# Emission plan of the AdaLN attention and MoE kernel: top-k routing step split into four Vector-engine pieces, gate broadcast and several side tasks moved in time

A Trainium2 kernel in raw Bass, reviewed for correctness before it was run.

## The reference

~~~python
import numpy as np
import jax
import jax.numpy as jnp
def _softmax(x, axis=-1):
    return jax.nn.softmax(x, axis=axis)
def _gelu(x):
    return jax.nn.gelu(x, approximate=True)
def _silu(x):
    return jax.nn.silu(x)
def _sigmoid(x):
    return jax.nn.sigmoid(x)
def _layernorm(x, axis=-1, eps=1e-05):
    m = jnp.mean(x, axis=axis, keepdims=True)
    v = jnp.var(x, axis=axis, keepdims=True)
    return (x - m) / jnp.sqrt(v + eps)
def _scatter_add(tgt, idx, src, axis=0):
    return tgt.at[idx].add(src)
def _segment_sum(src, seg, n):
    return jax.ops.segment_sum(src, seg, n)
kernel_name = 'mk_adaln_d1_jaxref_r8_cbb38b'
def setup_inputs(seed: int=0):
    np.random.seed(seed)
    _w = jnp.asarray
    def _L0_attn_setup():
        import jax, jax.numpy as jnp
        import numpy as np
        import math
        D = 128
        H = 16
        HEAD_D = D // H
        T = 256
        B = 4
        key = jax.random.key(seed)
        k1, k2, k3 = jax.random.split(key, 3)
        x = jax.random.normal(k1, (B, T, D), dtype=jnp.float32)
        w_attn = jax.random.normal(k2, (D, D + 2 * HEAD_D), dtype=jnp.float32) * (1.0 / math.sqrt(D))
        w_proj = jax.random.normal(k3, (D, D), dtype=jnp.float32) * (1.0 / math.sqrt(D))
        return {'x': x, 'w_attn': w_attn, 'w_proj': w_proj}
    _L0_attn_in = _L0_attn_setup()
    def _L0_ffn_setup():
        import jax, jax.numpy as jnp
        import numpy as np
        B, S, D, H, E, K = (2, 128, 128, 64, 16, 4)
        HS = 2 * H
        def silu(z):
            return z * jax.nn.sigmoid(z)
        key = jax.random.key(seed)
        ks = jax.random.split(key, 8)
        sc = lambda fan_in: 1.0 / np.sqrt(fan_in)
        x = jax.random.normal(ks[0], (B, S, D), jnp.float32)
        gate_w = jax.random.normal(ks[1], (E, D), jnp.float32) * sc(D)
        ws_in = jax.random.normal(ks[2], (D, HS), jnp.float32) * sc(D)
        vs_in = jax.random.normal(ks[3], (D, HS), jnp.float32) * sc(D)
        ws_out = jax.random.normal(ks[4], (HS, D), jnp.float32) * sc(HS)
        e_win = jax.random.normal(ks[5], (E, D, H), jnp.float32) * sc(D)
        e_vin = jax.random.normal(ks[6], (E, D, H), jnp.float32) * sc(D)
        e_wout = jax.random.normal(ks[7], (E, H, D), jnp.float32) * sc(H)
        return {'x': x, 'gate_w': gate_w, 'ws_in': ws_in, 'vs_in': vs_in, 'ws_out': ws_out, 'e_win': e_win, 'e_vin': e_vin, 'e_wout': e_wout}
    _L0_ffn_in = _L0_ffn_setup()
    _L0_c = _w((lambda *s: np.random.randn(*s).astype(np.float32) * 0.05)(2, 128))
    _L0_wmod = _w((lambda *s: np.random.randn(*s).astype(np.float32) * 0.05)(128, 6 * 128) * 128 ** (-0.5))
    _d = {'L0_attn_x': _L0_attn_in['x'], 'L0_attn_w_attn': _L0_attn_in['w_attn'], 'L0_attn_w_proj': _L0_attn_in['w_proj'], 'L0_ffn_gate_w': _L0_ffn_in['gate_w'], 'L0_ffn_ws_in': _L0_ffn_in['ws_in'], 'L0_ffn_vs_in': _L0_ffn_in['vs_in'], 'L0_ffn_ws_out': _L0_ffn_in['ws_out'], 'L0_ffn_e_win': _L0_ffn_in['e_win'], 'L0_ffn_e_vin': _L0_ffn_in['e_vin'], 'L0_ffn_e_wout': _L0_ffn_in['e_wout'], 'L0_c': _L0_c, 'L0_wmod': _L0_wmod}
    _x0 = _d['L0_attn_x']
    _d['L0_attn_x'] = jax.random.normal(jax.random.fold_in(jax.random.key(seed), 1), (2, 1024, 128), dtype=_x0.dtype)
    del _x0
    return _d
def reference(L0_attn_x, L0_attn_w_attn, L0_attn_w_proj, L0_ffn_gate_w, L0_ffn_ws_in, L0_ffn_vs_in, L0_ffn_ws_out, L0_ffn_e_win, L0_ffn_e_vin, L0_ffn_e_wout, L0_c, L0_wmod):
    def _L0_attn_ref(x, w_attn, w_proj):
        import jax, jax.numpy as jnp
        import numpy as np
        import math
        D = 128
        H = 16
        HEAD_D = D // H
        T = 256
        B = 4
        Bv, Tv, _ = x.shape
        qkv = x @ w_attn
        q = qkv[..., :D].reshape(Bv, Tv, H, HEAD_D).transpose(0, 2, 1, 3)
        k = qkv[..., D:D + HEAD_D]
        v = qkv[..., D + HEAD_D:]
        scale = 1.0 / math.sqrt(HEAD_D)
        att = jnp.einsum('bhqd,bkd->bhqk', q, k) * scale
        causal = jnp.tril(jnp.ones((Tv, Tv), dtype=bool))
        att = jnp.where(causal[None, None, :, :], att, -jnp.inf)
        att = jax.nn.softmax(att, axis=-1)
        y = jnp.einsum('bhqk,bkd->bhqd', att, v)
        y = y.transpose(0, 2, 1, 3).reshape(Bv, Tv, D)
        return y @ w_proj
    def _L0_ffn_ref(x, gate_w, ws_in, vs_in, ws_out, e_win, e_vin, e_wout):
        import jax, jax.numpy as jnp
        import numpy as np
        B, S, D, H, E, K = (2, 128, 128, 64, 16, 4)
        HS = 2 * H
        def silu(z):
            return z * jax.nn.sigmoid(z)
        b, s, d = x.shape
        T = b * s
        xf = x.reshape(T, d)
        g = jax.nn.sigmoid(xf @ gate_w.T)
        topv, topi = jax.lax.top_k(g, K)
        wn = topv / jnp.sum(topv, axis=-1, keepdims=True)
        combine = jnp.zeros_like(g).at[jnp.arange(T)[:, None], topi].add(wn)
        hin = jnp.einsum('td,edh->eth', xf, e_win)
        vin = jnp.einsum('td,edh->eth', xf, e_vin)
        h = silu(hin) * vin * combine.T[:, :, None]
        routed = jnp.einsum('eth,ehd->td', h, e_wout)
        shared = silu(xf @ ws_in) * (xf @ vs_in) @ ws_out
        return (shared + routed).reshape(b, s, d)
    x = L0_attn_x
    mod = (_silu(L0_c) @ L0_wmod).reshape(L0_c.shape[0], 6, 1, -1)
    sa, ca, ga, sb, cb, gb = (mod[:, 0], mod[:, 1], mod[:, 2], mod[:, 3], mod[:, 4], mod[:, 5])
    ga = (2 * (ga >= 0) - 1) * jnp.maximum(jnp.abs(ga), 0.25)
    gb = (2 * (gb >= 0) - 1) * jnp.maximum(jnp.abs(gb), 0.25)
    h = _layernorm(x, axis=-1) * (1 + ca) + sa
    x = x + ga * _L0_attn_ref(h, L0_attn_w_attn, L0_attn_w_proj)
    h = _layernorm(x, axis=-1) * (1 + cb) + sb
    x = x + gb * _L0_ffn_ref(h, L0_ffn_gate_w, L0_ffn_ws_in, L0_ffn_vs_in, L0_ffn_ws_out, L0_ffn_e_win, L0_ffn_e_vin, L0_ffn_e_wout)
    return x
_drawn_inputs = setup_inputs
def setup_inputs(seed=0):
    import zlib
    import numpy as np
    out = dict(_drawn_inputs(seed))
    spreads = {}
    factors = {}
    for name, (base, spread) in spreads.items():
        noise = np.random.default_rng([zlib.crc32(name.encode()), seed]).standard_normal(out[name].shape)
        drawn = base * np.exp(spread * noise) if base else spread * noise
        out[name] = jnp.asarray(drawn.astype(out[name].dtype))
    for name, factor in factors.items():
        out[name] = (out[name] * factor).astype(out[name].dtype)
    return out
~~~

## The kernel before

This version passed the check below.

Parts that the change does not touch are left out, as marked.

~~~python
import concourse.bass as bass
from concourse import mybir
from contextlib import ExitStack
def adaln_attention_moe_kernel(nc, x_d, w_attn_d, w_proj_d, gate_d, ws_in_d, vs_in_d, ws_out_d,
                               e_win_d, e_vin_d, e_wout_d, c_d, wmod_d, out_d):
    f32, bf16, f32r = mybir.dt.float32, mybir.dt.bfloat16, mybir.dt.float32r
    ALU, ACT, AX = mybir.AluOpType, mybir.ActivationFunctionType, mybir.AxisListType
    B, T, D = x_d.shape
    P = 128
    HD = (w_attn_d.shape[1] - D) // 2
    H = D // HD
    E, _, F = e_win_d.shape
    TOPK = 4
    TB = T // P
    NU = B * TB
    CH = 4 * P
    NC = B * T // CH
    CB = T // CH
    G = 4
    HG = H // G
    SCALE = float(HD) ** -0.5
    EPS = 1e-5
    LOW = -3.0e38
    NS, NM, NPB = 3, 3, 2
    FC = E * F // P
    EP, ET = FC // 2 + 1, FC // 4 + 1
    EC = P // F
    PRODUCTS = ((0, 2), (0, 1), (1, 1), (0, 0), (1, 0), (2, 0))
    SENDS = sorted(range(len(PRODUCTS)), key=lambda n: PRODUCTS[n][0])
    QROWS = len(PRODUCTS) * HD
    MG = 3
    MROWS = QROWS + 48
    SROWS = MROWS + 2
    LO_ROWS, MID_ROWS = HD, 3 * HD
    Q_MASK = (2.0 ** 51, 1.0, 2.0 ** -51)
    K_MASK = (0.0, -2.0 ** -27, -2.0 ** 24, -2.0 ** 75)
    CHUNKS = [c for half in range(CB) for c in range(half, NC, CB)]
    LAST = CHUNKS[-1]
    order = [u for c in CHUNKS for u in range(4 * c, 4 * c + 4)]
    place = {u: p for p, u in enumerate(order)}
    END = NC
    GROUPS = CHUNKS + [END]
    group = {c: (c, 4 * c, 4) for c in CHUNKS} | {LAST: (LAST, 4 * LAST, 3), END: (LAST, 4 * LAST + 3, 1)}
    turn_of = {c: i for i, c in enumerate(GROUPS)}
    group_of = {u: c for c in GROUPS for u in range(group[c][1], group[c][1] + group[c][2])}
    width = {c: P * group[c][2] for c in GROUPS}
# ... lines 47 to 54 left out
    for u in order:
        t = u % TB
        k0 = CH if t * P >= CH else 0
        if k0:
            jobs += [(u, 1, h, 1, 0, CH, False) for h in range(H)]
        w = (t + 1) * P - k0
        n = CH // w
        jobs += [(u, 0, h, n, k0, w, True) for h in range(0, H, n)]
    last_job = {u: max(j for j in range(len(jobs)) if jobs[j][0] == u) for u in order}
    blocks = [(u, kt, i == 0, i == u % TB) for u in order for i, kt in enumerate([u % TB, *range(u % TB)])]
    first_block = {u: next(n for n, x in enumerate(blocks) if x[0] == u) for u in order}
    last_block = {u: first_block[u] + u % TB for u in order}
    STEP = 0.87
    LEAD = 9
    SPACE = {"shift": 1.3, "oT": 1.7, "yT": 1.2, "proj": 1.4, "h2": 1.6, "route": 1.3, "combT": 1.3, "turn": 1.5, "gates": 1.3,
             "hT": 1.6, "q": 2.6, "k": 2.6, "v": 1.2, "gated": 0.0}
    RANK = ("shift", "gates", "proj", "yT", "oT", "hT", "q", "k", "v", "h2", "route", "combT", "turn", "down")
    plan = []
    side, smalls, vins = [], [], []
    st = dict(now=0.0, step=0, next_vin=0.0, job=0, free=0.0, ffn=0, up=0, h_ready={}, down=None)
    def then(x):
        kind, a = x[0], (*x, None)[1]
        now = st["now"]
        if kind == "split_max":
            smalls.append((now + 1.6, ("shift", a)))
        elif kind == "oT":
            smalls.append((now + 1.9, ("yT", a)))
        elif kind == "yT":
            smalls.append((now + 1.3, ("proj", a)))
        elif kind == "proj":
            c = group_of[a]
            if a == units(c).stop - 1:
                side.append((now + 0.5, ("norm2", c)))
        elif kind == "norm2":
            smalls.append((now + (4.0 if turn_of[a] < 3 else 2.5), ("h2", a)))
        elif kind == "h2" and a != END:
            side.append((now + (1.6 if turn_of[a] < 3 else 0.9), ("h2_split", a)))
            smalls.append((now + 1.6, ("route", a)))
            st["h_ready"][turn_of[a]] = now + (5.0 if turn_of[a] < 3 else 2.5)
        elif kind == "h2":
            plan.extend([("h2_split", a), ("route", a)])
            for f in range(1, FC + 1):
                for q in (side, vins):
                    for y in [y for y in q if y[1] in (("gate", LAST, f), ("vin", LAST, f))]:
                        q.remove(y)
                        plan.append(y[1])
                        if y[1][0] == "gate":
                            vins.append((now, ("vin", LAST, f)))
                        else:
                            plan.append(("down", LAST, f - 1))
            plan.extend([("up_end", 0), ("pick", a), *(("up_end", i) for i in range(1, EP))])
            plan.extend([("down", LAST, FC), ("gated", LAST), ("turn_end", 0), ("turn", LAST)])
            plan.extend([*(("turn_end", i) for i in range(1, ET)), ("down_end",)])
        elif kind == "route":
            side.append((now + 1.4, ("pick", a)))
        elif kind == "pick":
            smalls.append((now + 3.2, ("combT", a)))
        elif kind == "combT":
            side.append((now + 3.6, ("spread", a)))
        elif kind == "norm":
            smalls.append((now + 4.0, ("hT", a)))
        elif kind == "hT":
            smalls.append((now + 1.6, ("q", a)))
        elif kind == "q":
            side.append((now + 1.6, ("q_rest", a)))
            side.extend((now + 2.6 + 2.2 * i, ("q_send", a, n, 0, CH)) for i, n in enumerate(SENDS))
            smalls.append((now + 2.6, ("k", a)))
        elif kind == "k":
            side.append((now + 1.6, ("k_rest", a)))
            side.append((now + 2.6, ("k_mid", a)))
            side.append((now + 5.2, ("k_set", a)))
            smalls.append((now + 2.6, ("v", a)))
        elif kind == "spread":
            for f in range(1, FC + 1):
                side.append((now + (14.0 + 1.9 * f if a != LAST else 10.0 + 1.0 * f), ("gate", a, f)))
        elif kind == "gate":
            vins.append((now + (1.7 if a != LAST else 0.2), ("vin", a, x[2])))
        elif kind == "vin" and a == LAST:
            if x[2]:
                plan.append(("down", LAST, x[2] - 1))
        elif kind == "vin" and x[2] == FC:
            smalls.append((now + 1.0, ("down", a)))
        elif kind == "gated":
            smalls.append((now + 1.0, ("turn", a)))
    def emit(x):
        plan.append(x)
        then(x)
    first_step = [G * first_block[u] for u in order]
    cost = [0.07 + 0.565 * j[3] * j[5] / CH for j in jobs]
    due = []
    for p, u in enumerate(order):
        mine = [j for j in range(len(jobs)) if jobs[j][0] == u]
        spent, total = 0.0, sum(cost[j] for j in mine)
        begin = first_step[p - 1] - LEAD if p else -99
        for j in mine:
            due.append(begin + spent / total * (first_step[p] - LEAD - begin))
            spent += cost[j]
    def maxes():
        if vins and max(vins[0][0], st["next_vin"]) <= st["now"]:
            emit(vins.pop(0)[1])
            st["next_vin"] = st["now"] + (1.7 if plan[-1][1] != LAST else 1.0)
        while st["job"] < len(jobs) and due[st["job"]] <= st["step"]:
            one_max()
    def one_max():
        j = st["job"]
        st["job"] += 1
        plan.append(("max", j))
        if j == last_job[jobs[j][0]]:
            emit(("split_max", jobs[j][0]))
    def others():
        for x in sorted(side):
            if x[0] <= st["now"]:
                side.remove(x)
                emit(x[1])
        if st["down"]:
            c, f = st["down"]
            plan.append(("down", c, f))
            st["down"] = (c, f + 1)
            if f == FC:
                st["down"] = None
                st["free"] = st["now"] + 1.0
                side.append((st["now"] + 0.9, ("gated", c)))
                st["ffn"] += 1
            return
        ripe = sorted((x for x in smalls if x[0] <= st["now"]), key=lambda x: (RANK.index(x[1][0]), x[0]))
        if ripe and st["now"] >= st["free"]:
            x = ripe[0]
            smalls.remove(x)
            if x[1][0] == "down":
                st["down"] = (x[1][1], 0)
                return others()
            emit(x[1])
            st["free"] = st["now"] + SPACE[x[1][0]]
    def step(cost):
        st["now"] += cost
        maxes()
        others()
    c0, c1 = CHUNKS[0], CHUNKS[1]
    plan += [("stats", c0), ("silu",), ("norm", c0), ("warm", 11), ("cond",), ("warm", 2), ("stats", c1), ("norm", c1)]
    plan += [("hT", c0), ("warm", 3), ("q", c0), ("q_rest", c0)]
    plan += [("q_send", c0, n, s0, CH // 2) for s0 in (0, CH // 2) for n in SENDS]
    plan += [("k", c0), ("k_rest", c0), ("k_mid", c0), ("v", c0), ("k_set", c0)]
    side += [(4.0, ("stats", CHUNKS[2])), (6.0, ("stats", CHUNKS[3]))]
    smalls += [(5.0, ("gates",))]
    side += [(8.0, ("norm", CHUNKS[2])), (90.0, ("norm", CHUNKS[3])), (4.0, ("marks", c1)), (13.0, ("fetch",)), (34.0, ("w_split", 0)),
             (38.0, ("w_split", 1)), (41.0, ("w_split", 2)), (44.0, ("marks", CHUNKS[2])), (60.0, ("marks", CHUNKS[3])), (10.0, ("sentinels",))]
    def through_shift(u):
        while st["job"] <= last_job[u]:
            one_max()
        while ("shift", u) not in plan:
            x = next(x for x in smalls if x[1] == ("shift", u))
            smalls.remove(x)
            emit(x[1])
    def max_of(u):
        while st["job"] <= last_job[u]:
            one_max()
    plan += [("loads",), ("hT", c1), ("q", c1), ("q_rest", c1)]
    max_of(order[0])
    plan += [("k", c1), ("k_rest", c1), ("k_mid", c1)]
    while st["job"] <= last_job[order[1]]:
        one_max()
        plan.append(("fill", 2))
    plan += [("v", c1)]
    through_shift(order[0])
    side.extend((1.5 + 2.5 * i, ("q_send", c1, n, 0, CH)) for i, n in enumerate(SENDS))
    for j in range(6):
        one_max()
    plan += [("k_set", c1)]
    for n, (u, kt, first, last) in enumerate(blocks):
        if first:
            through_shift(u)
        k = st["up"]
        if k < NC and st["h_ready"].get(k, 1e9) <= st["now"] and st["ffn"] >= k:
            for f in range(FC + 1):
                plan.append(("hin", CHUNKS[k], f))
                step(0.7)
                if f == 0:
                    vins.append((st["now"] + 2.0, ("vin", CHUNKS[k], 0)))
            st["up"] += 1
        for i, g in enumerate(range(G)):
            if n and i == G - 1:
                plan.append(("pv", n - 1))
                if blocks[n - 1][3]:
                    plan.append(("evac", blocks[n - 1][0]))
                    smalls.append((st["now"] + 1.0, ("oT", blocks[n - 1][0])))
            plan.append(("scores", n, g))
            st["step"] += 1
            step(STEP)
    plan += [("pv", len(blocks) - 1), ("evac", order[-1])]
    smalls.append((st["now"] + 1.0, ("oT", order[-1])))
    while side or smalls or vins or st["down"]:
        step(0.9 if st["down"] else 0.3)
        k = st["up"]
        if k < NC and st["h_ready"].get(k, 1e9) <= st["now"] and st["ffn"] >= k:
            for f in range(FC + 1):
                plan.append(("hin", CHUNKS[k], f))
                step(0.7)
                if f == 0:
                    vins.append((st["now"] + 2.0, ("vin", CHUNKS[k], 0)))
            st["up"] += 1
    kinds = ("cond", "gates", "hT", "q", "k", "v", "shift", "oT", "yT", "proj", "h2", "route", "combT", "turn",
             "down_end")
    early = {"cond": 1, "q": 1, "v": 1}
    start, stop = plan.index(("scores", 0, 0)), plan.index(("evac", order[-1]))
    at, use, uses = {}, {}, [0] * 2
    late = [("oT", order[-1]), ("yT", order[-1]), ("proj", order[-1]), ("h2", END), ("route", END), ("down_end",)]
    for n, x in enumerate(plan):
        if x[0] in kinds or x[0] == "down" and x[2] == 0:
            x = x[:2]
            at[x] = early.get(x[0], 0) if n < start else int(x in late)
            use[x] = uses[at[x]]
            uses[at[x]] += 1
        if n == start:
            early_uses = uses[1]
    in_s = {x: n for n, x in enumerate(x for x in plan if x[0] in ("scores", "hin", "turn_end"))}
    in_m = {x: n for n, x in enumerate(x for x in plan if x[0] in ("max", "vin", "up_end"))}
    gate_no = {x: n for n, x in enumerate(x for x in plan if x[0] == "gate" and x[1] != LAST)}
    norms = [x for x in plan if x[0] in ("norm", "norm2")]
    norm_no = {x: n for n, x in enumerate(norms)}
    q_no = {x[1]: n for n, x in enumerate(x for x in plan if x[0] == "q")}
    stats_no = {x[1]: n for n, x in enumerate(x for x in plan if x[0] == "stats")}
    split_no = {x[1]: n for n, x in enumerate(x for x in plan if x[0] == "split_max")}
    xn_of = {("norm", c): ("hT", c) for c in CHUNKS} | {("norm2", c): ("h2", c) for c in GROUPS}
    ctx = ExitStack()
    with ctx:
        def sb(name, shape, dt):
            return ctx.enter_context(nc.sbuf_tensor(name, shape, dt))
        def sem(name):
            return ctx.enter_context(nc.semaphore(name))
# ... lines 284 to 296 left out
        comb_wide = sb("comb_wide", [P, FC, CH], f32)
        combT = sb("combT", [E, CH], f32)
        wq = sb("wq", [P, D], f32)
        wk = sb("wk", [P, P], f32)
# ... lines 301 to 338 left out
        SENT = E + TOPK
# ... lines 340 to 344 left out
        comb_d = nc.dram_tensor("comb_rows", [NC, E, CH], f32, kind="Internal").ap()
        bank = [ctx.enter_context(nc.psum_tensor(f"bank{i}", [P, CH], f32)) for i in range(8)]
# ... lines 347 to 387 left out
        def _(sp):
# ... lines 389 to 400 left out
            for x in plan:
                kind = x[0]
                if kind == "q_send":
# ... lines 404 to 409 left out
                    sp.dma_start(qa[HD * n:HD * (n + 1), b, :, t0:t0 + w],
                                 qp[i][:, q_no[c] % 2, s0:s0 + w]).then_inc(q_in_rest if s0 else q_in[c], 16)
                elif kind == "loads":
                    for c in CHUNKS[2:]:
# ... lines 414 to 432 left out
                elif kind == "combT":
                    c = x[1]
                    sp.wait_ge(small_read[at[x]], use[x] + 1)
                    sp.dma_start(comb_d[c, :, 0:width[c]], combT[:, 0:width[c]]).then_inc(comb_out[c], 16)
                elif kind == "spread":
                    c = x[1]
# ... lines 439 to 454 left out
        def _(gp):
            steps = [0]
            def own(ins):
                steps[0] += 1
                ins.then_inc(pool, 1)
                gp.wait_ge(pool, steps[0])
            def split(hi, lo, whole, done):
                own(gp.tensor_copy(hi, whole))
                gp.tensor_tensor(lo, whole, hi, ALU.subtract).then_inc(done, 1)
            gp.iota(rowno[:, :], pattern=[[0, 1]], base=0, channel_multiplier=1,
                    allow_small_or_imprecise_dtypes=True).then_inc(rows_ready, 1)
# ... lines 466 to 472 left out
            for i in range(MG):
                own(gp.affine_select(out=q_mark[:, :], in_=q_mark[:, :], compare_op=ALU.not_equal, fill=Q_MASK[i],
                                     base=MG * QROWS - i, pattern=[[1, P]], channel_multiplier=-MG))
            gp.tensor_copy(q_marks[:, :, :], q_mark[:, :].unsqueeze(1).broadcast_to([P, 4, P])).then_inc(q_marked, 1)
            own(gp.memset(k_mark[:, :], K_MASK[MG]))
            for i in range(MG, 0, -1):
# ... lines 479 to 483 left out
            for x in plan:
                kind = x[0]
                if kind in ("norm", "norm2"):
# ... lines 487 to 490 left out
                    else:
                        us = units(c)
                        gp.wait_ge(x1_stats, place[us.stop - 1] + 1)
                    own(gp.tensor_scalar(rstd[:, us], mv[:, us, 1], EPS, None, ALU.add))
                    gp.tensor_tensor(rstd[:, us], rstd[:, us], neg_half[:, 0:us.stop - us.start], ALU.pow).then_inc(rstd_ready, 1)
                    k = norm_no[x]
                    if x not in (("norm", c0), ("norm", c1), ("norm2", LAST), ("norm2", END)):
# ... lines 498 to 512 left out
                elif kind == "cond":
# ... lines 514 to 518 left out
                    own(gp.tensor_scalar(gs[:, 0, :], gs[:, 0, :], 0.25, None, ALU.max))
                    gp.tensor_tensor(gs[:, 0, :], gs[:, 0, :], gs[:, 1, :], ALU.mult).then_inc(gs_ready, 1)
                elif kind == "gates":
                    gp.wait_ge(small_read[at[x]], use[x] + 1)
# ... lines 523 to 529 left out
                    gp.tensor_tensor(w_projg[:, :, :], gw[:, 0, 0:B, :], w_proj[:, :].unsqueeze(1).broadcast_to([P, B, D]),
                                     ALU.mult).then_inc(projg_ready, 1)
                elif kind == "q_rest" and x[1] != c0:
                    c = x[1]
# ... lines 534 to 538 left out
                elif kind == "k_mid" and x[1] != c0:
                    c = x[1]
                    gp.wait_ge(k_mid, q_no[c] + 1)
                    gp.wait_ge(k_done, q_no[c])
                    gp.tensor_tensor(k_all[:, :], k_rest[:, :], k_mid_part[:, :], ALU.subtract).then_inc(k_left, 1)
                elif kind == "sentinels":
                    own(gp.memset(eg[:, :, E:SENT], -1.0))
                    for i in range(1, TOPK):
                        ins = gp.memset(eg[:, :, E + i:E + i + 1], -1.0 - i)
                    ins.then_inc(sent_ready, 1)
                elif kind == "w_split":
                    i = x[1]
# ... lines 551 to 564 left out
                elif kind == "gate" and x[1] != LAST:
                    c, f = x[1:]
                    gp.wait_ge(comb_in[c], 32)
                    gp.wait_ge(s_read, in_s["hin", c, f] + 1)
                    gp.tensor_tensor(sl[:, f, :], sl[:, f, :], comb_wide[:, f - 1, :], ALU.mult).then_inc(gated_up, 1)
        @block.scalar
        def _(act):
            act.dma_start(cT[:, :], c_d.rearrange("b d -> d b"), allow_slow_non_contiguous=True).then_inc(c_in, 16)
            act.dma_start(wmod[:, :, :], wmod_d.rearrange("k (j d) -> k j d", j=6)).then_inc(wmod_in, 16)
            for x in plan:
# ... lines 575 to 590 left out
                elif kind == "q":
# ... lines 592 to 594 left out
                    if k >= 2:
                        act.wait_ge(q_in[CHUNKS[k - 2]], len(PRODUCTS) * 16)
                        act.wait_ge(q_in_rest, len(PRODUCTS) * 16)
                    act.activation(qp[0][:, k % 2, :], small[at[x]][:, :], ACT.Copy).then_inc(q_hi, 1)
                elif kind == "k":
# ... lines 600 to 603 left out
                    if k:
                        act.wait_ge(small_read[at["k", CHUNKS[k - 1]]], use["k", CHUNKS[k - 1]] + 1)
                    act.activation(k_hi_part[:, :], small[at[x]][:, :], ACT.Copy, scale=has_mid[:, :]).then_inc(k_hi, 1)
                elif kind == "k_mid":
# ... lines 608 to 610 left out
                    if k:
                        act.wait_ge(k_left, k)
                    act.activation(k_mid_part[:, :], k_rest[:, :], ACT.Copy, scale=has_lo[:, :]).then_inc(k_mid, 1)
                elif kind == "shift":
                    u = x[1]
# ... lines 616 to 630 left out
                elif kind == "up_end":
                    i = x[1]
                    fs = slice(2 * i, min(2 * i + 2, FC + 1))
                    act.wait_ge(m_ready, in_m[x] + 1)
                    act.activation(up_end[:, fs, :], end_bank(x)[:, :, 0, :], ACT.Silu).then_inc(end_silu, 1)
                elif kind == "turn_end":
                    fs = slice(4 * x[1], min(4 * x[1] + 4, FC + 1))
# ... lines 638 to 660 left out
                elif kind == "combT":
                    c = x[1]
                    act.wait_ge(small_ready[at[x]], use[x] + 1)
                    if turn_of[c]:
                        act.wait_ge(comb_out[GROUPS[turn_of[c] - 1]], 16)
                    act.activation(combT[:, 0:width[c]], small[at[x]][0:E, 0:width[c]], ACT.Copy).then_inc(small_read[at[x]], 1)
                elif kind == "gated":
                    c = x[1]
# ... lines 669 to 673 left out
        def _(v):
            steps = [0]
            def own(ins):
                steps[0] += 1
                ins.then_inc(dve, 1)
                v.wait_ge(dve, steps[0])
            for x in plan:
                kind = x[0]
                if kind == "stats":
                    c = x[1]
                    v.wait_ge(x_in[c], 16)
                    for u in range(4 * c, 4 * c + 4):
                        steps[0] += 1
                        v.bn_stats(stat6[:, u, :], xs[:, u, :]).then_inc(dve, 1)
                    v.wait_ge(dve, steps[0])
                    for u in range(4 * c, 4 * c + 4):
                        ins = v.bn_aggr(mv[:, u, :], stat6[:, u, :])
# ... lines 691 to 709 left out
                elif kind == "cond":
# ... lines 711 to 718 left out
                    own(v.tensor_copy(mod[:, :, :], small[at[x]][:, 0:6 * B].rearrange("p (j b) -> p j b", b=B)))
                    v.tensor_scalar(mod[:, 1, :], mod[:, 1, :], 1.0, None, ALU.add).then_inc(small_read[at[x]], 1)
                    v.wait_ge(rows_ready, 1)
                    v.tensor_scalar(has_mid[:, :], rowno[:, :], float(MID_ROWS), None, ALU.is_lt)
                    v.tensor_scalar(has_lo[:, :], rowno[:, :], float(LO_ROWS), None, ALU.is_lt)
                    v.tensor_scalar(is_one[:, :], rowno[:, :], float(MROWS), None, ALU.is_ge).then_inc(rows_ready, 1)
                elif kind == "gates":
                    v.wait_ge(small_ready[at[x]], use[x] + 1)
# ... lines 727 to 729 left out
                elif kind == "q_rest":
# ... lines 731 to 734 left out
                    if k:
                        v.wait_ge(q_parts, k)
                        v.wait_ge(k_left, k)
                    v.tensor_tensor(q_left[:, :], small[at[q]][:, :], qp[0][:, k % 2, :], ALU.subtract
                                    ).then_inc(small_read[at[q]], 1)
                    if c == c0:
                        v.wait_ge(small_read[at[q]], use[q] + 1)
                        own(v.tensor_copy(qp[1][:, k % 2, :], q_left[:, :]))
                        v.tensor_tensor(qp[2][:, k % 2, :], q_left[:, :], qp[1][:, k % 2, :], ALU.subtract
                                        ).then_inc(q_parts, 1)
                elif kind == "k_rest":
                    c = x[1]
                    k = q_no[c]
                    v.wait_ge(k_hi, k + 1)
                    v.wait_ge(q_parts, k + 1)
                    v.scalar_tensor_tensor(k_rest[:, :], small[at["k", c]][:, :], is_one[:, :], k_hi_part[:, :],
                                           ALU.add, ALU.subtract).then_inc(small_read[at["k", c]], 1)
                elif kind == "k_mid" and x[1] == c0:
                    v.wait_ge(k_mid, 1)
                    v.tensor_tensor(k_all[:, :], k_rest[:, :], k_mid_part[:, :], ALU.subtract).then_inc(k_left, 1)
                elif kind == "k_set":
                    c = x[1]
# ... lines 757 to 760 left out
                elif kind == "v":
# ... lines 762 to 764 left out
                    v.tensor_copy(va[:, 4 * c:4 * c + 4, 0:HD], small[at[x]][:, 0:4 * HD].rearrange("p (t d) -> p t d", d=HD)
                                  ).then_inc(small_read[at[x]], 1)
                elif kind == "max":
                    u, part, h, n, k0, w, m = jobs[x[1]]
                    k = in_m[x]
                    v.wait_ge(m_ready, k + 1)
                    if x[1] and jobs[x[1] - 1][0] != u and place[u] >= 2:
                        v.wait_ge(max_split, place[u] - 1)
                    v.tensor_reduce(mn[:, place[u] % 2, part, h:h + n],
                                    m_bank[k % NM][:, 0:n * w].rearrange("p (n w) -> p n w", w=w), AX.X, ALU.max, negate=True
                                    ).then_inc(m_read, 1)
                elif kind == "split_max":
                    u = x[1]
                    s = place[u] % 2
                    v.wait_ge(m_read, in_m["max", last_job[u]] + 1)
                    if u % TB * P >= CH:
                        own(v.tensor_tensor(mn[:, s, 0, :], mn[:, s, 0, :], mn[:, s, 1, :], ALU.min))
                    whole = mn[:, s, 0, :]
                    if place[u] >= 2:
                        before = ("shift", order[place[u] - 2])
                        v.wait_ge(small_ready[at[before]], use[before] + 1)
                    own(v.tensor_copy(shift[:, s, 0, :], whole))
                    v.tensor_tensor(shift[:, s, 1, :], whole, shift[:, s, 0, :], ALU.subtract).then_inc(max_split, 1)
                elif kind == "oT":
                    u = x[1]
                    p = place[u] % 2
                    v.wait_ge(small_ready[at[x]], use[x] + 1)
                    o = small[at[x]][:, :].rearrange("p (h g c) -> p h g c", h=HG, g=G)
                    r = rec[:, p, :].rearrange("p (h g) -> p h g", h=HG)
                    own(v.reciprocal(r, o[:, :, :, HD]))
                    if place[u] >= 2:
                        before = ("yT", order[place[u] - 2])
                        v.wait_ge(small_ready[at[before]], use[before] + 1)
                    v.tensor_tensor(y[:, p, :].rearrange("p (g h d) -> p h g d", h=HG, g=G), o[:, :, :, 0:HD],
                                    r.unsqueeze(3).broadcast_to([P, HG, G, HD]), ALU.mult).then_inc(small_read[at[x]], 1)
                elif kind == "proj":
                    u = x[1]
                    v.wait_ge(small_ready[at[x]], use[x] + 1)
                    v.tensor_tensor(xs[:, u, :], xs[:, u, :], small[at[x]][:, 0:D], ALU.add).then_inc(small_read[at[x]], 1)
                    v.wait_ge(small_read[at[x]], use[x] + 1)
                    own(v.bn_stats(stat6[:, u, :], xs[:, u, :]))
                    v.bn_aggr(mv[:, u, :], stat6[:, u, :]).then_inc(x1_stats, 1)
                elif kind == "h2_split" and turn_of[x[1]] >= 3:
                    c = x[1]
                    k = turn_of[c] % 2
                    v.wait_ge(small_read[at["h2", c]], use["h2", c] + 1)
                    v.wait_ge(m_ready, in_m["vin", GROUPS[turn_of[c] - 2], FC] + 1)
                    whole, w = hT[:, group[c][0], cols(c)], width[c]
                    own(v.tensor_copy(hT_parts[:, k, 0, 0:w], whole))
                    v.tensor_tensor(hT_parts[:, k, 1, 0:w], whole, hT_parts[:, k, 0, 0:w], ALU.subtract).then_inc(h2_last, 1)
                elif kind == "pick":
                    c = x[1]
                    us, n = units(c), group[c][2]
                    r = ("route", c)
                    v.wait_ge(small_read[at[r]], use[r] + 1)
                    v.wait_ge(sent_ready, 1)
                    own(v.tensor_scalar(eg[:, us, 0:E], eg[:, us, 0:E], 1.0, None, ALU.add))
                    own(v.reciprocal(eg[:, us, 0:E], eg[:, us, 0:E]))
                    for i in range(n):
                        steps[0] += 1
                        v.max(top[:, i, :], eg[:, us.start + i, 0:E]).then_inc(dve, 1)
                    v.wait_ge(dve, steps[0])
                    own(v.tensor_copy(top[:, 0:n, TOPK:8], eg[:, us, E:SENT]))
                    for i in range(n):
                        steps[0] += 1
                        v.match_replace(out=rest[:, i, :], in_to_replace=top[:, i, :], in_values=eg[:, us.start + i, :],
                                        imm_value=0.0).then_inc(dve, 1)
                    own(v.tensor_reduce(tsum[:, 0, 0:n], top[:, 0:n, 0:TOPK], AX.X, ALU.add))
                    own(v.reciprocal(tsum[:, 1, 0:n], tsum[:, 0, 0:n]))
                    own(v.tensor_tensor(rest[:, 0:n, 0:E], eg[:, us, 0:E], rest[:, 0:n, 0:E], ALU.subtract))
                    v.tensor_tensor(eg[:, us, 0:E], rest[:, 0:n, 0:E], tsum[:, 1, 0:n].unsqueeze(2).broadcast_to([P, n, E]),
                                    ALU.mult).then_inc(share_ready, 1)
                elif kind == "gate" and x[1] == LAST:
                    c, f = x[1:]
                    v.wait_ge(comb_in[c], 32)
                    v.wait_ge(s_read, in_s["hin", c, f] + 1)
                    v.tensor_tensor(sl[:, f, 0:width[c]], sl[:, f, 0:width[c]], comb_wide[:, f - 1, 0:width[c]], ALU.mult
                                    ).then_inc(gated_last, 1)
                elif kind == "up_end":
                    i = x[1]
                    fs = slice(2 * i, min(2 * i + 2, FC + 1))
                    v.wait_ge(end_silu, i + 1)
                    v.tensor_tensor(up_end[:, fs, :], up_end[:, fs, :], end_bank(x)[:, :, 1, :], ALU.mult).then_inc(m_read, 1)
                elif kind == "turn_end":
                    i = x[1]
                    fs = slice(max(4 * i, 1), min(4 * i + 4, FC + 1))
                    e0, e1 = EC * (fs.start - 1), EC * (fs.stop - 1)
                    v.wait_ge(share_ready, turn_of[END] + 1)
                    v.wait_ge(m_read, in_m["up_end", (fs.stop - 1) // 2] + 1)
                    part = up_end[:, fs, :].rearrange("p f (s m) -> p (f s) m", m=F)
                    v.tensor_tensor(part, part, eg[:, units(END).start, e0:e1].unsqueeze(2).broadcast_to([P, e1 - e0, F]),
                                    ALU.mult).then_inc(end_mixed, 1)
                elif kind == "down_end":
                    u = units(END).start
                    v.wait_ge(small_ready[at[x]], use[x] + 1)
                    v.wait_ge(gb_ready, 1)
                    own(v.tensor_tensor(out_end, small[at[x]][:, 0:D], gb_wide[:, :], ALU.mult))
                    v.tensor_tensor(xs[:, u, :], xs[:, u, :], out_end, ALU.add).then_inc(small_read[at[x]], 1)
                elif kind == "vin":
                    c, f = x[1:]
                    k = in_m[x]
                    if f == 0:
                        v.wait_ge(s_read, in_s["hin", c, f] + 1)
                    elif c == LAST:
                        v.wait_ge(gated_last, f)
                    else:
                        v.wait_ge(gated_up, gate_no["gate", c, f] + 1)
                    v.wait_ge(m_ready, k + 1)
                    w = width[c]
                    v.tensor_tensor(sl[:, f, 0:w], sl[:, f, 0:w], m_bank[k % NM][:, 0:w], ALU.mult).then_inc(m_read, 1)
                elif kind == "turn":
                    c = x[1]
                    v.wait_ge(small_ready[at[x]], use[x] + 1)
                    v.tensor_tensor(xs[:, units(c), :], small[at[x]][:, 0:width[c]].rearrange("p (t d) -> p t d", d=D),
                                    xs[:, units(c), :], ALU.add).then_inc(small_read[at[x]], 1)
        @block.tensor
        def _(pe):
# ... lines 882 to 886 left out
            PARTS = ((0, 0), (1, 0), (0, 1))
            pe.wait_ge(consts, 1)
            for x in plan:
# ... lines 890 to 896 left out
                elif kind == "cond":
# ... lines 898 to 902 left out
                    ins.then_inc(small_ready[at[x]], 1)
                elif kind == "gates":
                    small_free(x)
                    for b in range(B):
# ... lines 907 to 911 left out
                elif kind in ("hT", "h2"):
                    c = x[1]
                    k = norm_no[("norm" if kind == "hT" else "norm2"), c]
                    pe.wait_ge(xn_ready, k + 1)
                    small_free(x)
                    for i in range(4 if kind == "hT" else group[c][2]):
                        ins = pe.transpose(small[at[x]][:, i * P:(i + 1) * P], xn[:, k % 2, i, :], ident[:, :])
                    ins.then_inc(small_ready[at[x]], 1)
# ... lines 920 to 1070 left out
                elif kind == "route":
                    c = x[1]
                    pe.wait_ge(small_read[at["gates",]], use["gates",] + 1)
                    pe.wait_ge(small_read[at["h2", c]], use["h2", c] + 1)
                    small_free(x)
# ... lines 1076 to 1079 left out
                elif kind == "combT":
                    c = x[1]
                    pe.wait_ge(share_ready, turn_of[c] + 1)
                    small_free(x)
                    for i in range(group[c][2]):
# ... lines 1085 to 1093 left out
_INS = ["L0_attn_x", "L0_attn_w_attn", "L0_attn_w_proj", "L0_ffn_gate_w", "L0_ffn_ws_in", "L0_ffn_vs_in",
        "L0_ffn_ws_out", "L0_ffn_e_win", "L0_ffn_e_vin", "L0_ffn_e_wout", "L0_c", "L0_wmod"]
def kernel(**inputs):
# ... lines 1097 to 1102 left out
    for name in _INS:
        a = _np.ascontiguousarray(inputs[name])
        arrays[f"in_{name}"] = a
        args.append(nc.dram_tensor(f"in_{name}", a.shape, _mybir.dt.from_np(a.dtype), kind="ExternalInput").ap())
    x = inputs["L0_attn_x"]
    args.append(nc.dram_tensor("out_x", x.shape, _mybir.dt.float32, kind="ExternalOutput").ap())
# ... lines 1109 to 1112 left out
~~~

## The change

The routing step that picks the top four experts is one long run of dependent Vector instructions. The change cuts it into four pieces, 0.8 apart in the planner's clock, so that max reductions and other Vector work fit between them. It also places the gate broadcast explicitly before the first scores, so that `w_projg` is ready early. Sends and marks of the second chunk, the last attention norm and the weight splits move earlier, while the expert fetch moves slightly later to leave the DMA queue to the q sends.

~~~diff
--- before.py
+++ after.py
@@ -101,15 +101,17 @@
                         if y[1][0] == "gate":
                             vins.append((now, ("vin", LAST, f)))
                         else:
                             plan.append(("down", LAST, f - 1))
-            plan.extend([("up_end", 0), ("pick", a), *(("up_end", i) for i in range(1, EP))])
+            plan.extend([("up_end", 0), *(("pick", a, i) for i in range(4)), *(("up_end", i) for i in range(1, EP))])
             plan.extend([("down", LAST, FC), ("gated", LAST), ("turn_end", 0), ("turn", LAST)])
             plan.extend([*(("turn_end", i) for i in range(1, ET)), ("down_end",)])
         elif kind == "route":
-            side.append((now + 1.4, ("pick", a)))
+            side.append((now + 1.4, ("pick", a, 0)))
+        elif kind == "pick" and x[2] < 3:
+            side.append((now + 0.8, ("pick", a, x[2] + 1)))
         elif kind == "pick":
-            smalls.append((now + 3.2, ("combT", a)))
+            smalls.append((now + 1.4, ("combT", a)))
         elif kind == "combT":
             side.append((now + 3.6, ("spread", a)))
         elif kind == "norm":
             smalls.append((now + 4.0, ("hT", a)))
@@ -194,11 +196,10 @@
     plan += [("hT", c0), ("warm", 3), ("q", c0), ("q_rest", c0)]
     plan += [("q_send", c0, n, s0, CH // 2) for s0 in (0, CH // 2) for n in SENDS]
     plan += [("k", c0), ("k_rest", c0), ("k_mid", c0), ("v", c0), ("k_set", c0)]
     side += [(4.0, ("stats", CHUNKS[2])), (6.0, ("stats", CHUNKS[3]))]
-    smalls += [(5.0, ("gates",))]
-    side += [(8.0, ("norm", CHUNKS[2])), (90.0, ("norm", CHUNKS[3])), (4.0, ("marks", c1)), (13.0, ("fetch",)), (34.0, ("w_split", 0)),
-             (38.0, ("w_split", 1)), (41.0, ("w_split", 2)), (44.0, ("marks", CHUNKS[2])), (60.0, ("marks", CHUNKS[3])), (10.0, ("sentinels",))]
+    side += [(8.0, ("norm", CHUNKS[2])), (50.0, ("norm", CHUNKS[3])), (0.2, ("marks", c1)), (18.0, ("fetch",)), (28.0, ("w_split", 0)),
+             (31.0, ("w_split", 1)), (34.0, ("w_split", 2)), (44.0, ("marks", CHUNKS[2])), (60.0, ("marks", CHUNKS[3])), (10.0, ("sentinels",))]
     def through_shift(u):
         while st["job"] <= last_job[u]:
             one_max()
         while ("shift", u) not in plan:
@@ -209,15 +210,15 @@
         while st["job"] <= last_job[u]:
             one_max()
     plan += [("loads",), ("hT", c1), ("q", c1), ("q_rest", c1)]
     max_of(order[0])
-    plan += [("k", c1), ("k_rest", c1), ("k_mid", c1)]
+    plan += [("k", c1), ("k_rest", c1), ("k_mid", c1), ("gates",)]
     while st["job"] <= last_job[order[1]]:
         one_max()
         plan.append(("fill", 2))
     plan += [("v", c1)]
     through_shift(order[0])
-    side.extend((1.5 + 2.5 * i, ("q_send", c1, n, 0, CH)) for i, n in enumerate(SENDS))
+    side.extend((0.5 + 1.3 * i, ("q_send", c1, n, 0, CH)) for i, n in enumerate(SENDS))
     for j in range(6):
         one_max()
     plan += [("k_set", c1)]
     for n, (u, kt, first, last) in enumerate(blocks):
@@ -812,29 +813,33 @@
                     whole, w = hT[:, group[c][0], cols(c)], width[c]
                     own(v.tensor_copy(hT_parts[:, k, 0, 0:w], whole))
                     v.tensor_tensor(hT_parts[:, k, 1, 0:w], whole, hT_parts[:, k, 0, 0:w], ALU.subtract).then_inc(h2_last, 1)
                 elif kind == "pick":
-                    c = x[1]
+                    c, part = x[1:]
                     us, n = units(c), group[c][2]
-                    r = ("route", c)
-                    v.wait_ge(small_read[at[r]], use[r] + 1)
-                    v.wait_ge(sent_ready, 1)
-                    own(v.tensor_scalar(eg[:, us, 0:E], eg[:, us, 0:E], 1.0, None, ALU.add))
-                    own(v.reciprocal(eg[:, us, 0:E], eg[:, us, 0:E]))
-                    for i in range(n):
-                        steps[0] += 1
-                        v.max(top[:, i, :], eg[:, us.start + i, 0:E]).then_inc(dve, 1)
-                    v.wait_ge(dve, steps[0])
-                    own(v.tensor_copy(top[:, 0:n, TOPK:8], eg[:, us, E:SENT]))
-                    for i in range(n):
-                        steps[0] += 1
-                        v.match_replace(out=rest[:, i, :], in_to_replace=top[:, i, :], in_values=eg[:, us.start + i, :],
-                                        imm_value=0.0).then_inc(dve, 1)
-                    own(v.tensor_reduce(tsum[:, 0, 0:n], top[:, 0:n, 0:TOPK], AX.X, ALU.add))
-                    own(v.reciprocal(tsum[:, 1, 0:n], tsum[:, 0, 0:n]))
-                    own(v.tensor_tensor(rest[:, 0:n, 0:E], eg[:, us, 0:E], rest[:, 0:n, 0:E], ALU.subtract))
-                    v.tensor_tensor(eg[:, us, 0:E], rest[:, 0:n, 0:E], tsum[:, 1, 0:n].unsqueeze(2).broadcast_to([P, n, E]),
-                                    ALU.mult).then_inc(share_ready, 1)
+                    if part == 0:
+                        r = ("route", c)
+                        v.wait_ge(small_read[at[r]], use[r] + 1)
+                        v.wait_ge(sent_ready, 1)
+                        own(v.tensor_scalar(eg[:, us, 0:E], eg[:, us, 0:E], 1.0, None, ALU.add))
+                        own(v.reciprocal(eg[:, us, 0:E], eg[:, us, 0:E]))
+                    elif part == 1:
+                        for i in range(n):
+                            steps[0] += 1
+                            v.max(top[:, i, :], eg[:, us.start + i, 0:E]).then_inc(dve, 1)
+                        v.wait_ge(dve, steps[0])
+                        own(v.tensor_copy(top[:, 0:n, TOPK:8], eg[:, us, E:SENT]))
+                    elif part == 2:
+                        for i in range(n):
+                            steps[0] += 1
+                            v.match_replace(out=rest[:, i, :], in_to_replace=top[:, i, :], in_values=eg[:, us.start + i, :],
+                                            imm_value=0.0).then_inc(dve, 1)
+                        own(v.tensor_reduce(tsum[:, 0, 0:n], top[:, 0:n, 0:TOPK], AX.X, ALU.add))
+                    else:
+                        own(v.reciprocal(tsum[:, 1, 0:n], tsum[:, 0, 0:n]))
+                        own(v.tensor_tensor(rest[:, 0:n, 0:E], eg[:, us, 0:E], rest[:, 0:n, 0:E], ALU.subtract))
+                        v.tensor_tensor(eg[:, us, 0:E], rest[:, 0:n, 0:E],
+                                        tsum[:, 1, 0:n].unsqueeze(2).broadcast_to([P, n, E]), ALU.mult).then_inc(share_ready, 1)
                 elif kind == "gate" and x[1] == LAST:
                     c, f = x[1:]
                     v.wait_ge(comb_in[c], 32)
                     v.wait_ge(s_read, in_s["hin", c, f] + 1)
~~~

## The check

The check is the build for the chip, then a run in the instruction-level simulator with its race detector on. The run must end, and the outputs must be finite and agree with the reference within bounds. The ways it can end:

A. it passes
B. a data race: two accesses to the same memory (SBUF, PSUM or DRAM) that nothing orders, a PSUM bank conflict among them
C. a semaphore race: a wait that different increments can meet, or an increment or clear that is not ordered with a wait and can change what the wait sees
D. deadlock or hang: instructions wait on each other for ever, whether the build finds the cycle, the simulator stops, or the run times out
E. NaN or inf turns up in an output or on the way
F. wrong values: finite, but they differ from the reference by more than the check allows
G. a read of memory that was never written or still holds another tile's data, or an access out of bounds
H. the build refuses the kernel: no space, an operand or instruction that the hardware rules do not allow, or a check of the builder such as low-precision accumulation
I. the chip stops the program with an error

## The review, before the run

Every engine walks the same `plan` and filters it by kind. A moved item is safe when each of its waits is met by items earlier in the plan, and when the buffers it uses are guarded by counts taken from the final plan (`use`, `in_m`, `norm_no`, `q_no`).

**Split of `pick`.** `("pick", a, 3)` is the only piece that falls through to the `combT` entry, because `x[2] < 3` is tested first. `share_ready` is raised only in the `else` piece, so it still counts one per group. `combT` waits for `turn_of[c] + 1`, and `turn_end` for `turn_of[END] + 1` = 5, from five groups.

Other Vector work can now run between the pieces. The Trainium skill page "VectorE: DVE Perf Modes" says that same-engine order does not make a read after write safe, so each cut must be closed.
- Piece 0 ends in `own(v.reciprocal(...))`.
- Piece 1 ends in `own(v.tensor_copy(top...))`.
- Piece 2 ends in `own(v.tensor_reduce(tsum...))`. That wait covers the `match_replace` increments, since `steps[0]` counts them.

No shown branch other than `pick` touches `top`, `rest` or `tsum`, and `sent_ready` is waited for in piece 0. The name `part` is assigned in each branch that uses it.

**Two groups interleaving in `top`, `rest`, `tsum`.** This would corrupt values. The pieces take about 2.6 to 5 time units, while consecutive chunks finish at least 35 apart.

LAST against END is the closest pair. Counting from the evacuation of unit 14:
- Route comes at about 10, pieces at 11.5 to 14.5, `combT` near 16 and `spread` near 19.5.

Thus `("pick", LAST, ·)` and `("spread", LAST)` have left `side` before the END branch emits its four pieces in a row. The gate/vin flush there still finds its entries.

**`gates` before the first scores.** `early` has no entry for it, so it stays on bank 0, after `k` of c1 and before `shift`. The bank is freed by `k_rest`, which raises `small_read` after waiting for `k_hi`, so the ACT read is covered too. GpSimd reaches `gates` after `q_rest` and `k_mid` of c1, and SP's c1 sends need nothing later from it. `loads` and `cond` precede it. `early_uses` concerns bank 1 only and does not change. `fill` runs next. Like `warm`, it should write neither small bank, since `warm` already runs while `hT` and `cond` are being read there.

**Least trusted place.** The GpSimd body of `gates` and the SP `fetch` body are not shown. If `w_proj` came with `fetch`, GpSimd would stop at `gates` until time 18. A q send of CHUNKS[2] could then precede `fetch` on SP and wait on GpSimd, closing a cycle. The earlier plan also ran `gates` (5) before `fetch` (13) and had `loads` before both, which makes `loads` or the prologue the likely source.

**`norm` of CHUNKS[3] at 50.** The order becomes c0, c1, CHUNKS[2], norm2 c0, this one, norm2 c1. As number 4 it reuses `xn[0]`, last read by `hT` of CHUNKS[2] near 13. Number 5 reuses `xn[1]` after `h2` of c0. It runs well before `proj` rewrites `xs` and `mv` of that chunk. Its q, k and v outrank `combT` of c0 and may push it to about 62. The c0 down then ends near 106, `hin` of c1 follows, and the c1 gates come near 116, so that order holds.

**Marks, sends, fetch, splits.** Marks and sends of c1 move earlier and stand ahead of their first readers, the chunk-2 max jobs at step 15. `fetch` (18) stays before `w_split` (28, 31, 34), which stays before the first `hin` (about 53). `comb_wide` gets its first `spread` later still.

**Shapes, numerics, build.** Operands and arithmetic are identical, and no allocation changes. The new tuples sort without type clashes.

Chances: A 0.87, B 0.03, C 0.01, D 0.05, E 0.005, F 0.015, G 0.01, H 0.01, I 0.00.

Forecast: A

## The result

The version deadlocked.

~~~text
DeadlockException: Deadlock detected!
simulate(): machine quiescent with 9 timeline(s) still parked — deadlock:
  core 0 I-177: parked on SemWait { wait: SyncWait { sync_type: semaphore, id: 186, ant_name: Some("gated_up"), wait_mode: sem_ge_imm, wait_value: Some(8), wait_reg: None }, receive_overhead_ns: 0 }
  core 0 I-2158: parked on SemWait { wait: SyncWait { sync_type: semaphore, id: 167, ant_name: Some("m_ready"), wait_mode: sem_ge_imm, wait_value: Some(179), wait_reg: None }, receive_overhead_ns: 7 }
  core 0 I-2160: parked on DeviceAcquire { device: Engine { engine: DVE, component: WAIT_STAGE }, role: OTHER, parts: DeviceParts { mask: 65535, mode: 0 } }
  core 0 I-393: parked on SemWait { wait: SyncWait { sync_type: semaphore, id: 184, ant_name: Some("comb_in2"), wait_mode: sem_ge_imm, wait_value: Some(32), wait_reg: None }, receive_overhead_ns: 8 }
  core 0 I-4127: parked on SemWait { wait: SyncWait { sync_type: semaphore, id: 120, ant_name: Some("shift_in6"), wait_mode: sem_ge_imm, wait_value: Some(16), wait_reg: None }, receive_overhead_ns: 12 }
  core 0 I-930: parked on SemWait { wait: SyncWait { sync_type: semaphore, id: 165, ant_name: Some("s_ready"), wait_mode: sem_ge_imm, wait_value: Some(134), wait_reg: None }, receive_overhead_ns: 8 }
  core 0 I-932: parked on DeviceAcquire { device: Engine { engine: Activation, component: WAIT_STAGE }, role: OTHER, parts: DeviceParts { mask: 65535, mode: 0 } }
  core 0 I-934: parked on DeviceAcquire { device: Engine { engine: Activation, component: WAIT_STAGE }, role: OTHER, parts: DeviceParts { mask: 65535, mode: 0 } }
  core 0 I-936: parked on DeviceAcquire { device: Engine { engine: Activation, component: WAIT_STAGE }, role: OTHER, parts: DeviceParts { mask: 65535, mode: 0 } }
  Core 0: SP waits for PL, PL waits for SP.
  Core 0: SP is stuck at I-177 (DMACopy, kernel.py:445): gated_up (Sem186) is 2 and must be >= 8. PL I-394 (TensorTensor, kernel.py:570) would add 1, but comes 1 instruction after I-393, where PL is stuck; 21 more instructions would add to it.
  Core 0: PL is stuck at I-393 (EventSemaphore, just before kernel.py:570): comb_in2 (Sem184) is 0 and must be >= 32. SP I-177 (DMACopy, kernel.py:445) would add 16, but SP is stuck at it; 1 more instruction would add to it.
  Core 0: DVE is stuck at I-2158 (TensorReduce, kernel.py:774): m_ready (Sem167) is 178 and must be >= 179. PE I-4130 (Matmult, kernel.py:888) would add 1, but comes 2 instructions after I-4127, where PE is stuck; 166 more instructions would add to it.
[cut]
~~~

## The repair

A later version passed the same check. Against the failing version:

~~~diff
--- before.py
+++ after.py
@@ -191,24 +191,29 @@
         st["now"] += cost
         maxes()
         others()
     c0, c1 = CHUNKS[0], CHUNKS[1]
     plan += [("stats", c0), ("silu",), ("norm", c0), ("warm", 11), ("cond",), ("warm", 2), ("stats", c1), ("norm", c1)]
     plan += [("hT", c0), ("warm", 3), ("q", c0), ("q_rest", c0)]
     plan += [("q_send", c0, n, s0, CH // 2) for s0 in (0, CH // 2) for n in SENDS]
     plan += [("k", c0), ("k_rest", c0), ("k_mid", c0), ("v", c0), ("k_set", c0)]
     side += [(4.0, ("stats", CHUNKS[2])), (6.0, ("stats", CHUNKS[3]))]
-    side += [(8.0, ("norm", CHUNKS[2])), (50.0, ("norm", CHUNKS[3])), (0.2, ("marks", c1)), (18.0, ("fetch",)), (28.0, ("w_split", 0)),
+    side += [(8.0, ("norm", CHUNKS[2])), (116.0, ("norm", CHUNKS[3])), (0.2, ("marks", c1)), (18.0, ("fetch",)), (28.0, ("w_split", 0)),
              (31.0, ("w_split", 1)), (34.0, ("w_split", 2)), (44.0, ("marks", CHUNKS[2])), (60.0, ("marks", CHUNKS[3])), (10.0, ("sentinels",))]
     def through_shift(u):
         while st["job"] <= last_job[u]:
             one_max()
         while ("shift", u) not in plan:
+            while st["down"]:
+                others()
+            for x in [x for x in side if x[1][0] == "gated"]:
+                side.remove(x)
+                emit(x[1])
             x = next(x for x in smalls if x[1] == ("shift", u))
             smalls.remove(x)
             emit(x[1])
     def max_of(u):
         while st["job"] <= last_job[u]:
             one_max()
     plan += [("loads",), ("hT", c1), ("q", c1), ("q_rest", c1)]
     max_of(order[0])
     plan += [("k", c1), ("k_rest", c1), ("k_mid", c1), ("gates",)]
~~~

## Which parts matter

Each of these was run through the same check:

- only the part of the repair at lines 200 to 200 (from `side += [(8.0, ("norm", CHUNKS[2])), (50.0, ("norm", CHUNKS[3])), (0.2`) of the failing version: deadlocked, as before
- only the part of the repair at lines 206 to 206 (from `x = next(x for x in smalls if x[1] == ("shift", u))`) of the failing version: deadlocked, as before

## Why

The printed deadlock is a cycle between SP and GpSimd over the order of `gate` entries in the plan.

**The cycle.** `NC` is 4 and `CHUNKS` is [0, 2, 1, 3], so `comb_in2`, by its index, belongs to the second chunk. `FC` is 16·64/128 = 8. SP stands at a copy into `comb_in2` that first needs `gated_up` ≥ 8, a count equal to the eight gates of chunk 0. That SP code is left out, but the value fits `FC`.

`gated_up` is 2, so GpSimd's third gate is already one of chunk 2, held at `gp.wait_ge(comb_in[c], 32)`. The plan order is therefore: both spreads, two gates of chunk 0, a gate of chunk 2, then the rest of chunk 0. SP, earlier in the plan, waits for chunk 0's later gates. GpSimd cannot reach them past chunk 2's gate, which waits for SP.

PE, DVE and ACT only follow. Unit 6 starts at block 31, since 1+2+3+4+1+2+3+4+5+6 = 31. Its first scores are number 31·4 + 9 `hin` = 133, so `s_ready` ≥ 134 and `shift_in6` fit it. On DVE, 175 max jobs are due by step 124. With three `vin` that gives 178. Only `vin` 0 to 2 of chunk 0 can have passed with `gated_up` at 2.

**Why the order broke.** Gates are due at spread + 14 + 1.9f and are emitted by time alone. Chunk 2's first gate can precede chunk 0's third only if the two spreads lie less than about 3.8 apart. At planner time about 114 (124·0.87 + 9·0.7), `vin` 2 had been emitted and `vin` 3 had not, so chunk 0's spread lies near 93 to 95.

`(50.0, ("norm", CHUNKS[3]))` caused the delay. `RANK` puts hT, q, k and v ahead of h2, route and combT. A hand replay of `smalls` has h2 of chunk 0 ripe near 51. Shift, proj and oT take the slots until about 54, when hT of `CHUNKS[3]` ripens. From then on unit work and q, k and v win every slot, and h2 goes out near 76. Route and combT follow near 83 and 90. Chunk 2's h2 comes near 84 and its spread between two and four after chunk 0's. The replay is approximate, but agrees with the counts.

**The repair.** Moving that norm to 116 takes its hT, q, k and v out of chunk 0's way and so, by the same replay, should remove this inversion. It does not suffice: that line alone still deadlocked, and so did the `through_shift` part alone. Both are needed.

The second part guards another hazard. `others()` returns early while `st["down"]` is set, so ordinary small work never falls inside a down that runs through `st["down"]`. `through_shift` bypassed that. A shift placed between down pieces would make PE wait for the bank's read. That read can only follow the later last piece. The added `while st["down"]: others()` finishes the pieces. Emitting `gated` before the shift matters because ACT is in order: otherwise it would stop at the shift, before the read that frees the bank. That code is partly left out, so this is inferred.

The repair cures by ordering; it drops no wait. The four-way `pick` body and the earlier marks and sends stay unchanged.

**Not settled.** The messages of the two partial runs are not printed. Whether 90.0 in place of 116.0 would do was not run. What brought a down and a forced shift together is not shown.

## On a chip

It would hang on the chip as well: SP and GpSimd each wait in order for a semaphore that only the other's later instruction raises. The Trainium skill's "Debugging Trainium Hangs" names an unsatisfiable set of semaphore waits as a cause of hangs, and such a run ends in an execution timeout.

## The review in hindsight

The review reached the guilty line and the right mechanism, then put the delay at the wrong place: "Its q, k and v outrank `combT` of c0 and may push it to about 62. The c0 down then ends near 106, `hin` of c1 follows, and the c1 gates come near 116, so that order holds." It assumed that h2 and route of chunk 0 were already out. `RANK` lists hT, q, k and v ahead of those two as well. Replaying `smalls` from about 51, with `SPACE` rounded up to steps of 0.87, shows that h2 gets no slot for some 25 units.

"consecutive chunks finish at least 35 apart" made the same jump: it used the end of a chunk's attention as if it fixed the time of its routing. In the failing plan the two routes come only a few units apart, so the clearance claimed for the pick buffers rested on the same wrong number.

Chunk 0's gates are ordered against chunk 2's only by planner times. The `("gate", a, f)` entries in `side` carry no check that the previous chunk's gates are out, whereas `hin` does check `st["ffn"] >= k`. That contrast was readable.

The least trusted place named, the hidden bodies of `gates` and `fetch`, does not appear in the cause. The direct removal in `through_shift`, which skips the `st["down"]` test, was not examined.

## What to carry to other kernels

When a static plan is built by a priority queue and one item moves earlier, replay the queue and look at every lower-ranked kind it can starve, starting with the first of a chain. Check that entries two chunks share through one buffer are ordered by a condition and not only by estimated times. Check too that every path that takes work out of the queue directly obeys the exclusions of the ordinary path. After one deadlock is cured, expect a second: here each half of the repair alone still deadlocked.
